# A change to a kernel

A Trainium2 kernel in raw Bass. Each change is traced through the code before it is run; then its result is given, and at the end why.

## The inputs

The reference program's inputs, by name, type and shape:

~~~text
x: float32 [3125, 256]
src: int32 [50000]
dst: int32 [50000]
edge_weight1: float32 [50000, 1]
L0_gnn_mW1: float32 [513, 256]
L0_gnn_mb1: float32 [256]
L0_gnn_ln_g: float32 [256]
L0_gnn_ln_b: float32 [256]
L0_gnn_mW2: float32 [256, 256]
L0_gnn_mb2: float32 [256]
L0_gnn_uW1: float32 [512, 256]
L0_gnn_ub1: float32 [256]
L0_gnn_uW2: float32 [256, 256]
L0_gnn_ub2: float32 [256]
L0_mix_Wqkv: float32 [1536, 256]
L0_mix_Wout: float32 [256, 512]
L0_mix_bout: float32 [256]
L0_ffn_gamma: float32 [256]
L0_ffn_beta: float32 [256]
L0_ffn_Wr: float32 [256, 8]
L0_ffn_br: float32 [8]
L0_ffn_W1: float32 [8, 256, 512]
L0_ffn_b1: float32 [8, 512]
L0_ffn_W2: float32 [8, 512, 256]
L0_ffn_b2: float32 [8, 256]
~~~

## The kernel

This version passes the check below. Parts that the changes do not touch are left out, as marked.

~~~python
import concourse.bass as bass
from concourse import mybir
from contextlib import ExitStack
F32 = mybir.dt.float32
F32R = mybir.dt.float32r
F16 = mybir.dt.float16
BF16 = mybir.dt.bfloat16
I32 = mybir.dt.int32
U32 = mybir.dt.uint32
U16 = mybir.dt.uint16
ALU = mybir.AluOpType
ACT = mybir.ActivationFunctionType
AX = mybir.AxisListType
# ... lines 14 to 16 left out
class Steps:
    def __init__(self, engine, semaphore):
        self.engine, self.semaphore, self.count, self.turns = engine, semaphore, 0, None
    def did(self, instruction):
        instruction.then_inc(self.semaphore, 1)
        self.count += 1
    def join(self):
        self.engine.wait_ge(self.semaphore, self.count if self.turns is None else self.turns + self.count)
# ... lines 25 to 28 left out
        self.turns, self.count = None, self.start + self.per_turn * trips
def gps_layer(nc, x, src, dst, edge_weight1, mW1, mb1, ln_g, ln_b, mW2, mb2, uW1, ub1, uW2, ub2,
              Wqkv, Wout, bout, gamma, beta, Wr, br, W1, b1, W2, b2, out):
    N, D = x.shape
    E = src.shape[0]
    NP = 125
    NB = N // NP
    EC = E // NP
# ... lines 37 to 39 left out
    G = 2
    UE = 128 * G
    TURN = 10
    CHUNK = 4
    GC = 25
    GP = (GC + 1) // 2
    FIELDS = 3
    LAG = 0
    NEAR = 5
    PIECES = 6
    GROUPS = EC // GC
# ... lines 51 to 60 stand in the diff
    NQ = Wqkv.shape[0] // 3
    HEADS = NQ // HD
    QC = NQ // 128
    NE, _, HID = W1.shape
    HC = HID // 128
    TOPK = 2
    SLOT_TILES = (TOPK * N + NE * 127) // 128
# ... lines 68 to 73 stand in the diff
    row_list = nc.dram_tensor("row_list", [TILES * 128], F16).ap()
    weight_rows = nc.dram_tensor("weight_rows", [2, TILES * 128], F32).ap()
# ... lines 76 to 78 left out
    with ctx:
        def sem(name):
            return ctx.enter_context(nc.semaphore(name))
        base = (nc.sbuf_base + 31) // 32 * 32
        place, size_of, filled, cursor = {}, {}, {}, [base]
        def region(name, size):
            place[name], size_of[name], filled[name] = cursor[0], size, 0
            cursor[0] += (size + 31) // 32 * 32
        def at(name, shape, dt, owner, byte=0):
            return nc.alloc_sbuf_tensor_at(name, shape, dt, offset=place[owner] + byte)
# ... lines 89 to 99 left out
        region("res", NODE)
        region("blocks", NODE)
        assert KD * 128 == D
        region("turned", NODE)
        region("src_hi", NODE)
        region("src_lo", NODE)
# ... lines 106 to 112 stand in the diff
        xn = at("xn_t", [128, ROWS_AHEAD, D], F32, "work", 10240)
        xnT_lo = at("xnT_lo_t", [128, NB, KD, 128], F32R, "blocks")
        agg = at("agg_t", [128, NB, D], F32, "blocks")
# ... lines 116 to 118 left out
        src_lo = at("src_lo_t", [128, NB, D], F32R, "src_lo")
        recs = at("recs_t", [128, TILES, 2], F32, "edges")
# ... lines 121 to 124 left out
        def first_use(name, shape, dt, owner="blocks"):
            t = at(name, shape, dt, owner, early[0])
            early[0] += nbytes(shape, dt)
            return t
# ... lines 129 to 132 left out
        run_of = at("run_of_t", [32, RUN_ROWS], F32, "src_lo", 8192)
# ... lines 134 to 139 left out
        count_f, cum_f = (first_use(n, [32, EC], F32, "turned") for n in ("count_f_t", "cum_f_t"))
        from_f = first_use("from_f_t", [32, EC], F32, "turned")
        from_i, from_j = (at(n, [32, EC], I32, "work", 8256 + 1600 * i) for i, n in enumerate(("from_i_t", "from_j_t")))
        from_h = at("from_h_t", [32, 2, EC], F16, "work", 11456)
        assert early[0] <= NODE
        early[0] = 24736
        group_n, group_k, group_o, group_d, group_c, first_k = (
            first_use(n, [32, GROUPS], F32, "src_lo")
# ... lines 148 to 162 stand in the diff
            sorting[0] += nbytes(shape, dt)
            assert sorting[0] <= NODE + 8192
# ... lines 165 to 192 left out
        hot = at("hot_t", [128, 2, G, 128], F32, "work", 20480)
# ... lines 194 to 198 left out
        msg2 = at("msg2_t", [128, 2, G, D], F32, "work", 30720)
# ... lines 200 to 222 left out
        BATCH = 5
# ... lines 224 to 235 left out
        w2_lo = at("w2_lo_t", [128, KD, D], F32R, "weights", filled["weights"] + 2048)
        woutT = w("woutT", [128, QC, D])
        mixP = w("mixP", [128, QC, D])
        uw1_sb = at("uw1_sb", [128, KD, D], F32, "weights", filled["weights"] - 4 * QC * D)
        mixP_byte = filled["weights"] - 4 * QC * D
        k_n.append(at("k_n2", [128, NQ], F32, "weights", mixP_byte))
        mixG_hi = w("mixG_hi", [128, KD, D], F32R)
        uw2_sb = w("uw2_sb", [128, KD, D])
# ... lines 244 to 250 stand in the diff
        bw_cut = s("bw_cut", [4, D], F32R)
        bw_sel = s("bw_sel", [4, 128], F32R)
# ... lines 253 to 255 left out
        x_sum = at("x_sum", [128, NB], F32, "edges", 5376)
        x_mean = at("x_mean", [128, NB], F32, "edges", 5504)
        x_sq = at("x_sq", [128, NB], F32, "edges", 5632)
# ... lines 259 to 270 left out
        eps_col = s("eps_col", [128, 1])
        stats = s("stats", [128, NB, 6])
# ... lines 273 to 279 stand in the diff
        lb_bc = at("lb_bc_t", [128, KD, 128], F32, "work", 17408)
        shift = at("shift_t", [128, D], F32, "work", 18432)
        beta_bc = at("beta_bc_t", [128, KD, 128], F32, "work", 14336)
        chunk_to = s("chunk_to", [128, GROUPS, RUNS], I32)
# ... lines 284 to 288 left out
        minus_half = s("minus_half", [128, 4])
        eps_sum = s("eps_sum", [128, 2 * G])
# ... lines 291 to 300 stand in the diff
        nw_y = e("nw_y", [128, TURN, G])
        nw_b = e("nw_b", [128, TURN, G])
        nw_v = e("nw_v", [128, 2, G])
        est_pairs = est[:].rearrange("p t j f -> p t (j f)")
        row_n = at("row_n", [128, NE], F32, "edges", 1600)
        row_0 = at("row_0", [128, NE], F32, "edges", 1632)
        hot_k = at("hot_k", [128, NE, KT], F32, "edges")
        hot_p = at("hot_p", [128, NE, KT], F32, "edges", 3200)
        logits = at("logits", [128, NB, NE], F32, "edges", 4800)
        top_v = at("top_v", [128, NB, NE], F32, "edges", 5600)
        top_e = at("top_e", [128, NB, 8], U32, "edges", 6400)
        top_f = inside("top_f", [128, TOPK, NB], F32, "late")
        slot_i = inside("slot_i", [128, TOPK, NB], I32, "late")
        slot_f = inside("slot_f", [128, TOPK, NB], F32, "late")
        wgt = inside("wgt", [128, TOPK, NB], F32, "late")
        wtmp = inside("wtmp", [128, NB], F32, "late")
        nbias = at("nbias", [128, NB], F32, "edges", 1696)
        e_cum = inside("e_cum", [128, NE], F32, "late")
        e_cnt = inside("e_cnt", [128, NE], F32, "late")
        e_int = inside("e_int", [128, NE], I32, "late")
# ... lines 321 to 335 left out
        def bank(b, n=512, rows=128, first=0):
            return ps[0:rows, b, first:first + n]
# ... lines 338 to 341 left out
        dve_step, act_step, pool_step = sem("dve_step"), sem("act_step"), sem("pool_step")
        wT_ps, wT_sb = sem("wT_ps"), sem("wT_sb")
        src_in, onehot_ok, place_ps, placed, prep_ps, prep_ok = (sem(n) for n in (
# ... lines 345 to 362 left out
        assert sum(len(TILES_OF[g]) for g in range(GROUPS)) == NB
# ... lines 364 to 374 left out
        msg1T_ps, msg1T_sb, msg1T_lo_sb, msg2_ps, msg2_sb, sum_ps, sum_sb = (sem(n) for n in (
# ... lines 376 to 378 left out
        var2_ok, sd2_ok, rstd2_ok, xm_ok, x2T_ps, x2T_sb, logit_ps = (sem(n) for n in (
            "var2_ok", "sd2_ok", "rstd2_ok", "xm_ok", "x2T_ps", "x2T_sb", "logit_ps"))
# ... lines 381 to 383 left out
        token_ok, xm_out, total_in, list_ok, list_read, rows_ok = (sem(n) for n in (
            "token_ok", "xm_out", "total_in", "list_ok", "list_read", "rows_ok"))
# ... lines 386 to 406 left out
        def here(m, count):
            return not isinstance(m, int) or 0 <= m < count
# ... lines 409 to 416 left out
        def after(engine, semaphore, count):
            if not isinstance(count, int) or count > 0:
                engine.wait_ge(semaphore, count)
        def registers(engine, table, first, count, largest):
            _, values = nc.values_load_multi_w_load_instructions(
# ... lines 422 to 441 stand in the diff
                    if isinstance(n, int):
                        low, high = max(first, 0), min(first + 4, SLOT_TILES)
                    else:
                        low, high = first, first + 4
                    if isinstance(n, int) and high <= low:
                        continue
                    count = high - low if isinstance(n, int) else 4
                    skip = low - first if isinstance(n, int) else 0
# ... lines 450 to 454 left out
        block = ctx.enter_context(nc.Block())
        @block.sync
        def _(sp):
# ... lines 458 to 465 left out
            for k in range(KD):
# ... lines 467 to 473 stand in the diff
                sp.dma_start(bw[2 * half:2 * half + 1, :], mb1.rearrange("(a n) -> a n", a=1)).then_inc(bw_in, 16)
                sp.dma_start(bw[2 * half + 1:2 * half + 2, :], mW1[2 * D:2 * D + 1, :]).then_inc(bw_in, 16)
            sp.dma_start(w2c_raw[:], mW2.rearrange("(k p) n -> p k n", p=128)).then_inc(small_in, 16)
            with nc.allow_non_contiguous_dma("vectors of 256 values, one value a partition"):
# ... lines 478 to 485 left out
            def load_table():
                sp.wait_ge(scattered, 16 * GROUPS * RUNS)
# ... lines 488 to 498 left out
            sp.wait_ge(chunk_ok, GROUPS)
            sp.wait_ge(chunk_ps, GROUPS)
            sp.wait_ge(zeros_out, 16)
            sp.wait_ge(total_zero, 16)
            for h, part in enumerate((src_hi, src_lo)):
                for row in range(NP, HR):
                    sp.dma_start(part[row:row + 1].bitcast(F32), bw_cut[2 * h + 1:2 * h + 2, :].bitcast(F32).unsqueeze(1)
                                 .broadcast_to([1, NB, D])).then_inc(bw_in, 16)
# ... lines 507 to 519 left out
            for h, m in enumerate(range(0, UNITS, NEAR)):
                some = min(NEAR, UNITS - m)
                if h >= 2:
                    sp.wait_ge(hotT_sb, m - NEAR)
                sp.dma_start(near_rows[h % 2][:, 0:some, :].rearrange("p k e -> p (k e)"),
                             row_list[m * UE:(m + some) * UE].partition_broadcast(128)).then_inc(near_in[h % 2], 16)
                if h >= 2:
                    sp.wait_ge(pre_ps, m - NEAR)
# ... lines 528 to 563 left out
        @block.gpsimd
        def _(pool):
            st = Steps(pool, pool_step)
            st.did(pool.memset(pick_h[:], 0.0))
# ... lines 568 to 574 stand in the diff
            pool.memset(zero_chunks[:], 0.0).then_inc(fills, 1)
            st.did(pool.memset(edge_h[:, :, :, GC:2 * GP], 0.0))
            st.join()
            pool.affine_select(out=ident[:], in_=ident[:], compare_op=ALU.not_equal, fill=1.0, base=0,
                               pattern=[[-1, 128]], channel_multiplier=1).then_inc(consts, 1)
            pool.affine_select(out=earlier[:], in_=ones[:], compare_op=ALU.is_gt, fill=0.0, base=0,
                               pattern=[[1, 128]], channel_multiplier=-1).then_inc(consts, 1)
            st.did(pool.affine_select(out=sel_f[:], in_=ones[0:4, :], compare_op=ALU.not_equal, fill=0.0, base=-1,
# ... lines 583 to 590 left out
            pool.iota(row_col[:], [[0, 1]], base=1, channel_multiplier=1,
                      allow_small_or_imprecise_dtypes=True).then_inc(consts, 1)
            one_h = pool.memset(earlier_h[:], 1.0)
            st.did(one_h)
            st.did(pool.iota(pairs_f[:], [[1, 128], [0, 2]], channel_multiplier=0,
                             allow_small_or_imprecise_dtypes=True))
            st.did(pool.memset(half_col[:], 0.5))
# ... lines 598 to 604 stand in the diff
            st.did(pool.affine_select(out=backward[:], in_=ident[0:32, 0:32], compare_op=ALU.not_equal, fill=-1.0, base=-1,
                                      pattern=[[1, 32]], channel_multiplier=-1))
            pool.affine_select(out=group_c[:], in_=group_c[:], compare_op=ALU.is_ge, fill=0.0, base=-NB,
                               pattern=[[0, GROUPS]], channel_multiplier=1).then_inc(sort_consts, 1)
            pool.iota(run_of[:], [[1, RUN_ROWS]], channel_multiplier=0,
                      allow_small_or_imprecise_dtypes=True).then_inc(sort_consts, 1)
            pool.iota(run_row[:], [[128, RUNS]], channel_multiplier=1,
                      allow_small_or_imprecise_dtypes=True).then_inc(sort_consts, 1)
# ... lines 613 to 617 left out
            pool.affine_select(out=earlier_h[:], in_=earlier_h[:], compare_op=ALU.is_ge, fill=1.0, base=NP,
                               pattern=[[0, 128]], channel_multiplier=-1).then_inc(sort_consts, 1)
# ... lines 620 to 662 left out
            def gather(k):
                for j in range(G):
                    pool.indirect_dma_start(
                        out=msg1[:, k, j, :], out_offset=None, in_=dst_table,
                        in_offset=bass.IndirectOffsetOnAxis(stage_idx[:, G * k + j:G * k + j + 1], 0)).then_inc(row_in[k], 16)
# ... lines 668 to 681 left out
            pool.memset(agg[:], 0.0).then_inc(fills, 1)
# ... lines 683 to 693 left out
            pool.iota(token[:], [[0, TOPK], [1, NB]], base=1, channel_multiplier=NB,
                      allow_small_or_imprecise_dtypes=True).then_inc(token_ok, 1)
            pool.iota(spare_row[:], [[0, 1]], base=N + 1, channel_multiplier=1,
                      allow_small_or_imprecise_dtypes=True).then_inc(token_ok, 1)
# ... lines 698 to 709 left out
            def fetch(n):
                if n < SLOT_TILES:
                    after(pool, sxT_ps, n - 3)
                    pool.indirect_dma_start(
                        out=slot_x[n % 4][:], out_offset=None, in_=xm_table,
                        in_offset=bass.IndirectOffsetOnAxis(from_row[:, n:n + 1], 0)).then_inc(slot_in[n % 4], 16)
# ... lines 716 to 729 left out
        def _(pe):
# ... lines 731 to 733 left out
            for b in range(NB):
                pe.wait_ge(onehot_ok, b + 1)
                m = pe.matmul(bank(6, EC, rows=NB), pick_h[0:NP, NB - 1 - b:2 * NB - 1 - b], onehot[0:NP, b, :],
                              start=(b == 0), stop=(b == NB - 1))
            m.then_inc(prep_ps, 1)
            pe.wait_ge(consts, N_CONST)
            pe.wait_ge(prep_ok, CHUNKS_OK)
# ... lines 741 to 747 stand in the diff
                    m = turn(bank(4 - 2 * c + q // 4, 128, first=q % 4 * 128), wkv_nat[:, q, c * 128:c * 128 + 128], 128)
                m.then_inc(wT_ps, 1)
            pe.wait_ge(sort_consts, N_SORT)
            pe.wait_ge(from_in, 32)
            for b in range(NB):
                if b >= 4:
                    pe.wait_ge(placed, b - 3)
                pe.matmul(bank(b % 4, EC, rows=NP), earlier_h[0:HR, 0:NP], onehot[0:HR, b, :], start=True, stop=True)\
                  .then_inc(place_ps, 1)
                if b == 3:
                    pe.wait_ge(prep_ok, RUNS_D_OK)
# ... lines 759 to 765 stand in the diff
            for c in range(KD):
                turn_kv(c)
# ... lines 768 to 784 left out
            pe.wait_ge(prep_ok, UNITS_OK)
# ... lines 786 to 813 left out
            pe.wait_ge(sort_ok, GROUPS)
# ... lines 815 to 819 left out
            pe.wait_ge(prep_ok, UNITS_OK)
# ... lines 821 to 828 left out
            for t in range(NB):
                b = 2 + 2 * (t % 2)
                if t == 0:
                    pe.wait_ge(sort_ok, GROUPS)
                    pe.wait_ge(chunk_ok, GROUPS)
# ... lines 834 to 906 left out
            blk = {}
            def edge_step(n, k, turn_weights):
                late, kl = n - LAG, (k - LAG) % TURN
# ... lines 910 to 919 left out
                if here(m_, UNITS):
                    pe.wait_ge(msg1T_sb, m_ + 1)
                    after(pe, msg2_sb, m_ - 1)
                    o = [bank(5 + (kl + 1) % 2, D, first=j * D) for j in range(G)]
                    part = lambda t, j, c: t[:, (kl + 1) % 2, c * UE + j * 128:c * UE + j * 128 + 128]
                    for j in range(G):
# ... lines 926 to 928 left out
                        if j == 0:
                            pe.wait_ge(msg1T_lo_sb, m_ + 1)
# ... lines 931 to 938 stand in the diff
                        pe.wait_ge(weights_in[k // NEAR], turn_weights)
                    after(pe, pre_sb, n - 1)
# ... lines 941 to 957 stand in the diff
            with pe.Fori(FROM, UNITS // TURN - 1) as i:
                for k in range(TURN):
                    edge_step(TURN * i + k, k, 16 * i + 16)
            for n in range(PEEL, LAST):
# ... lines 962 to 968 stand in the diff
                for k in range(KD):
                    for i, t in enumerate(CH[c]):
                        m = turn(bank(k, NP, first=i * NP), agg[0:NP, t, k * 128:k * 128 + 128], NP)
# ... lines 972 to 1030 left out
            def slots_step(n, k):
# ... lines 1032 to 1044 left out
                if here(m_, SLOT_TILES):
                    pe.wait_ge(slot_in[(k + 2) % 4], 16 * ((m_ - (k + 2) % 4) // 4) + 16 if isinstance(m_, int)
# ... lines 1047 to 1073 left out
        def stage_dst(act, t):
# ... lines 1075 to 1077 left out
            act.activation(dst_stage[t % 2][0:NP, :], bank(6 + t % 2, D, rows=NP), ACT.Copy).then_inc(dst_sb, 1)
        @block.scalar
        def _(act):
            A = act.activation
            act.wait_ge(prep_ok, FROM_OK)
# ... lines 1083 to 1102 left out
            act.wait_ge(prep_ok, BOUNDS_OK)
            def reach(g):
# ... lines 1105 to 1107 left out
                A(reached_f[0:NB + 1], run_of[0:NB + 1], ACT.Sign, bias=group_o[0:NB + 1, g:g + 1]).then_inc(act_step, 1)
# ... lines 1109 to 1139 left out
            act.wait_ge(sort_ps, GROUPS)
            act.wait_ge(chunk_ps, GROUPS)
            act.wait_ge(zeros_out, 16)
            act.wait_ge(total_zero, 16)
            for t in range(NB):
                act.wait_ge(tab_ps, t + 1)
                A(src_hi[0:NP, t, :], bank(SRC_BANK[t % 4], D, rows=NP), ACT.Copy).then_inc(src_hi_ok, 1)
# ... lines 1147 to 1163 left out
            act.wait_ge(scattered, 16 * GROUPS * RUNS)
# ... lines 1165 to 1186 left out
            def edge_step(n, k, turn_rows):
                late, kl = n - LAG, (k - LAG) % TURN
                m_ = late - 6
                if here(m_, UNITS):
                    act.wait_ge(msg1T_ps, m_ + 1)
                    after(act, msg2_ps, m_ - 1)
                    A(msg1T_hi[:, kl % 2], bank(3 + kl % 2), ACT.Copy, bias=1.0 / ROOT_D).then_inc(msg1T_sb, 1)
                m_ = late - 5
                kk = (kl - 5) % TURN
                if here(m_, UNITS):
                    act.wait_ge(rstd_ok, m_ // 2 + 1 if isinstance(m_, int) else pairs + (k - LAG - 5) // 2 + 1)
# ... lines 1198 to 1306 left out
        def _(dve):
            st = Steps(dve, dve_step)
            def step(ins):
                st.did(ins)
                st.join()
            R = slice(0, NP)
            B, C = slice(0, NB), slice(0, NB + 1)
# ... lines 1314 to 1321 left out
            for b in range(NB):
                dve.tensor_scalar(onehot[R, b, :], blk_h[R], float(b), None, ALU.is_equal).then_inc(onehot_ok, 1)
            dve.wait_ge(prep_ps, COUNTS_PS)
            dve.wait_ge(sort_consts, N_SORT)
            step(dve.tensor_copy(count_f[B], bank(6, EC, rows=NB)))
            step(dve.tensor_tensor_scan(cum_f[B], count_f[B], count_f[B], 0.0, ALU.add, ALU.bypass))
            by_group = lambda t: t[B].rearrange("p (g c) -> p g c", c=GC)
            step(dve.tensor_tensor(count_f[B], cum_f[B], count_f[B], ALU.subtract))
            step(dve.tensor_tensor(group_n[B], by_group(cum_f)[:, :, GC - 1], by_group(count_f)[:, :, 0], ALU.subtract))
            step(dve.tensor_scalar(group_i[B], group_n[B], float(CHUNK - 1), None, ALU.add))
# ... lines 1332 to 1342 stand in the diff
            dve.wait_ge(prep_ps, STARTS_PS)
            starts = bank(7, GROUPS, rows=NB + 1, first=320)
            step(dve.scalar_tensor_tensor(group_d[B], starts[B], float(CHUNK), by_group(count_f)[:, :, 0], ALU.mult, ALU.subtract))
            step(dve.tensor_tensor(by_group(from_f), by_group(count_f),
                                   group_d[B].unsqueeze(2).broadcast_to([NB, GROUPS, GC]), ALU.add))
            step(dve.tensor_copy(from_i[B], from_f[B]))
            step(dve.tensor_scalar(from_j[B], from_i[B], 6, None, ALU.logical_shift_right))
            st.did(dve.tensor_copy(from_h[B, 0], from_j[B]))
            step(dve.tensor_scalar(from_i[B], from_i[B], 63, None, ALU.bitwise_and))
            step(dve.tensor_copy(from_h[B, 1], from_i[B]))
            dve.tensor_copy(nw_t[B, 0, 0:1], from_f[B, 0:1]).then_inc(prep_ok, 1)
            dve.wait_ge(prep_ok, FROM_OK)
# ... lines 1355 to 1365 stand in the diff
            st.did(dve.tensor_scalar(place_j[R], dst_i[R], 6, 6, ALU.logical_shift_right, ALU.logical_shift_left))
            st.did(dve.tensor_copy(edge(w1_h), by_col(d2_f)))
# ... lines 1368 to 1376 left out
            for b in range(NB):
                dve.wait_ge(place_ps, b + 1)
                after(dve, placed, b)
                dve.copy_predicated(place_f[R], onehot[R, b, :].bitcast(U16), bank(b % 4, EC, rows=NP)).then_inc(placed, 1)
                if b == 4:
                    dve.wait_ge(prep_ps, RUNS_D_PS)
                    step(dve.tensor_copy(group_i[C], bank(7, GROUPS, rows=NB + 1, first=352)))
                    step(dve.tensor_scalar(group_j[C], group_i[C], 255, None, ALU.bitwise_and))
                    step(dve.tensor_tensor(group_i[C], group_i[C], group_j[C], ALU.subtract))
                    st.did(dve.tensor_copy(group_h[C, :, 0], group_i[C]))
# ... lines 1387 to 1393 stand in the diff
            step(dve.tensor_scalar(place_j[R], place_i[R], 2, 127, ALU.logical_shift_right, ALU.bitwise_and))
            step(dve.tensor_copy(edge(lane_h), by_col(place_j)))
            step(dve.tensor_scalar(place_j[R], place_i[R], 9, 2, ALU.logical_shift_right, ALU.logical_shift_left))
            step(dve.tensor_scalar(place_i[R], place_i[R], CHUNK - 1, None, ALU.bitwise_and))
# ... lines 1398 to 1411 left out
            for g in range(GROUPS):
# ... lines 1413 to 1423 left out
                if g == 1:
# ... lines 1425 to 1427 left out
                    dve.tensor_tensor(res_shift[R], x_mean[R], rstd[R], ALU.mult).then_inc(scale_ok, 1)
# ... lines 1429 to 1456 left out
            for t in range(NB):
# ... lines 1458 to 1470 left out
                dve.tensor_tensor(k_n[t % 3][R].rearrange("p (h d) -> p h d", d=HD),
                                  ps[R, b, :].rearrange("p (h d) -> p h d", d=HD),
                                  kv_rs[R].unsqueeze(2).broadcast_to([NP, HEADS, HD]), ALU.mult).then_inc(kn_ok, 1)
                st.did(dve.tensor_tensor(res[R, t, :], res[R, t, :], bias_bc[R, :], ALU.add))
                if t == 1:
# ... lines 1476 to 1485 left out
                    dve.memset(nw_t[:], 0.0).then_inc(wrg_ok, 1)
                if t == 7:
                    dve.wait_ge(router_ps, 1)
                    step(dve.tensor_tensor(shift[:], bank(7, D), mb2_bc[:], ALU.add))
                    for k in range(KD):
                        st.did(dve.scalar_tensor_tensor(w2c[:, k, :], shift[:], 1.0 / D, w2c[:, k, :], ALU.mult, ALU.add))
                    step(dve.tensor_scalar(cum[:, 0:NE], bank(7, NE, first=256), -1.0 / D, None, ALU.mult))
                    for k in range(KD):
                        st.did(dve.tensor_tensor(wrc[:, k, :], wrc[:, k, :], cum[:, 0:NE], ALU.add))
                    st.did(dve.tensor_tensor(logit0[:], bank(7, NE, first=288), br_bc[:], ALU.add))
# ... lines 1496 to 1509 stand in the diff
                    dve.tensor_tensor(uw1x_lo[:], uw1x_sb[:], uw1x_hi[:].bitcast(F32), ALU.subtract)\
# ... lines 1511 to 1514 left out
            st.did(dve.tensor_copy(pair(k_n[0][0:HD, :])[:, :, 0:HD], pair(bank(6, rows=HD))[:, :, 0:HD]))
            st.did(dve.tensor_copy(pair(k_n[0][HD:128, :])[:, :, HD:128], pair(ps[HD:128, 6, :])[:, :, HD:128]))
            st.join()
            dve.memset(nw_t[:], 0.0).then_inc(diag_ok, 1)
# ... lines 1519 to 1522 left out
            for c in range(KD):
                dve.wait_ge(mixG_sb, c + 1)
                dve.scalar_tensor_tensor(mixG_lo[:, c, :], bank(2 + c, D), 1.0 / N, mixG_hi[:, c, :].bitcast(F32),
                                         ALU.mult, ALU.subtract).then_inc(w_lo_ok, 1)
            for t in range(NB):
                dve.wait_ge(mixed_ps, t + 1)
                dve.tensor_tensor(res[R, t, :], res[R, t, :], bank(t % 2, D, rows=NP), ALU.add).then_inc(mixed_ok, 1)
            blk = {}
            def edge_step(n, k, turn, turn_near, turn_rows):
                m_ = n + 1
                kk = (k + 1) % TURN
                if here(m_, UNITS):
                    if kk % NEAR == 0:
                        dve.wait_ge(near_in[kk // NEAR], turn_near)
# ... lines 1537 to 1542 left out
                if pair_on:
                    slot = (k - 4) % TURN
                    dve.wait_ge(pow_ok, m_ // 2 + 1 if isinstance(m_, int) else pairs + (k - 4) // 2 + 1)
                    dve.scalar_tensor_tensor(shifts, est[:, slot:slot + 2, :, 1], -1.0, nw_y[:, slot:slot + 2, :],
                                             ALU.mult, ALU.mult).then_inc(rstd_ok, 1)
                if k == 0:
                    unpack_blocks(mybir.EngineType.DVE, blk, turn)
# ... lines 1550 to 1566 stand in the diff
                    dve.wait_ge(msg1_sb, m_ + 1)
                    dve.bn_stats(est_pairs[:, kk, :], msg1[:, kk].rearrange("p j n -> p n j")).then_inc(spread_ok, 1)
                if here(n, UNITS):
# ... lines 1570 to 1574 left out
                if here(m_, UNITS):
                    after(dve, sum_ps, m_ - 1)
                    rows = recs[:, bass.ds(G * m_, G), 1:2]
                    dve.tensor_tensor(hot[:, (k + 1) % 2, :, 0:NP], iota[:, 1:NP + 1].unsqueeze(1).broadcast_to([128, G, NP]),
                                      rows.broadcast_to([128, G, NP]), ALU.is_equal).then_inc(hot_ready, 1)
            dve.wait_ge(mixG_sb, KD)
            step(dve.tensor_scalar(w2_hi[:], w2c[:], ROOT_D, None, ALU.mult))
            dve.scalar_tensor_tensor(w2_lo[:], w2c[:], ROOT_D, w2_hi[:].bitcast(F32), ALU.mult, ALU.subtract).then_inc(w_lo_ok, 1)
# ... lines 1583 to 1605 left out
            def raw_logits(t):
                if t >= 0:
                    dve.wait_ge(logit_ps, t + 1)
                    dve.tensor_copy(logits[R, t, :], bank(7, NE, rows=NP, first=t * NE)).then_inc(logit_ok, 1)
            def spread_of(c):
                T = slice(CH[c][0], CH[c][-1] + 1)
                st.join()
                dve.tensor_scalar(rstd[R, T], meanvar[R, T, 1], 1.0 + EPS, EPS * EPS, ALU.mult, ALU.add).then_inc(var2_ok, 1)
# ... lines 1614 to 1635 left out
            for c, blocks in enumerate(CH):
                if c + 1 < len(CH):
                    add_hidden(c + 1)
                for t in blocks:
                    raw_logits(t - 3)
                    dve.wait_ge(upd_ps, t + 1)
                    dve.tensor_tensor(res[R, t, :], res[R, t, :], bank(4 + t % 2, D, rows=NP), ALU.add).then_inc(x2_ok, 1)
# ... lines 1643 to 1678 left out
            dve.tensor_copy(nw_t[R, 0, 0:1], row_n[R, 0:1]).then_inc(hotk_ok, 1)
# ... lines 1680 to 1706 left out
            for g in range(KT // BATCH):
                if g >= 2:
                    dve.wait_ge(list_read, g - 1)
                C = slice(BATCH * g, BATCH * g + BATCH)
# ... lines 1711 to 1716 left out
                for v, value in enumerate((token, wgt_m)):
                    dve.tensor_tensor(tile_val[R, g % 2, :, v], tile_hot[R, g % 2], wide(value, SLOT_TILES), ALU.mult)                       .then_inc(list_ok, 1)
# ... lines 1719 to 1741 left out
            def slots_step(n, k):
# ... lines 1743 to 1758 left out
                if here(m_, SLOT_TILES):
                    if k == 0:
                        dve.wait_ge(sz_sb, m_)
                        some = min(4, SLOT_TILES + 2 - n) if isinstance(n, int) else 4
                        dve.tensor_copy(gate_now[:, 0:some], gate[:, bass.ds(n, some)]).then_inc(gate_ok, 1)
# ... lines 1764 to 1804 left out
~~~

## The check

Each version is built for the chip and then run in the instruction-level simulator with its race detector on. The run must end, and the outputs must be finite and agree with the reference within bounds. A version can fail by a data race, a semaphore race, a deadlock, NaN or inf, wrong values, a read of memory that it has not written, or a refusal by the build. The simulator fills memory that was never written with NaN and refuses most reads of bytes that still belong to an earlier tile. The race detector takes semaphore waits and drains, with what follows from them, as order. Queue order serves between TensorE's matmuls and transposes, except in the row-tile case below; on another engine it does not order a compute instruction's write after an earlier compute instruction's read, whatever the distance. It also counts as data races, when nothing orders them, two engines on one PSUM bank and 32-partition quadrant, reads included; two matmuls from different row tiles of one tiling mode into one bank and quadrant; and two Pool instructions in which different Q7 cores both read or both write the same 16 partitions, the cores being counted from each operand's start partition. A wait on an engine's compute instruction covers its earlier compute instructions. Most reads of SBUF or PSUM bytes last written under another tensor's name are refused, padding included.

## Change 1, to the kernel above

~~~diff
--- before.py
+++ after.py
@@ -51,10 +51,10 @@
     RUNS = -(-(NP * GC + NB * (CHUNK - 1)) // (CHUNK * 128))
     RUN_ROWS = 128 * RUNS
     PLACES = RUNS * CHUNK
-    UNIT_CHUNKS = UE // CHUNK
-    UNITS = ((E + NB * GROUPS * (CHUNK - 1)) // CHUNK + NB * (UNIT_CHUNKS - 1)) // UNIT_CHUNKS
-    TILES = UNITS * G
-    CHUNKS = UNITS * UNIT_CHUNKS
+    TILE_CHUNKS = 128 // CHUNK
+    TILES = ((E + NB * GROUPS * (CHUNK - 1)) // CHUNK + NB * (TILE_CHUNKS - 1)) // TILE_CHUNKS
+    UNITS = TILES // G
+    CHUNKS = TILES * TILE_CHUNKS
     LOADS = 4
     LT = TILES // LOADS
     HD = 64
@@ -68,6 +68,7 @@
     KT = TOPK * NB
     HR = NP + 2
     assert EC % GC == 0 and TILES % LOADS == 0 and LT <= 128 and CHUNK * RUN_ROWS <= 4096 and NP + 2 <= 128
+    assert TILES == UNITS * G and UNITS % 2 == 0 and TILES <= RUN_ROWS
     assert NP * NB == N and NP * EC == E and SLOT_TILES % 2 == 0 and D == 256
     dst_table = nc.dram_tensor("dst_table", [N, D], F32).ap()
     sorted_edges = nc.dram_tensor("sorted_edges", [2 * CHUNKS + GROUPS * RUN_ROWS, FIELDS * CHUNK], F32).ap()
@@ -106,7 +107,7 @@
         region("edges", TILES * 16 + 128)
         region("work", 34 * 1024)
         region("weights", 32 * 1024)
-        region("small", 9920)
+        region("small", 10208)
         ctx.enter_context(nc.sbuf_tensor("arena", [128, (cursor[0] - base) // 4], F32))
         res = at("res_t", [128, NB, D], F32, "res")
         ROWS_AHEAD = 4
@@ -148,15 +149,16 @@
             for n in ("group_n_t", "group_k_t", "group_o_t", "group_d_t", "group_c_t", "first_k_t"))
         group_i, group_j = (first_use(n, [32, GROUPS], I32, "src_lo") for n in ("group_i_t", "group_j_t"))
         group_h = first_use("group_h_t", [32, GROUPS, 2], BF16, "src_lo")
-        unit_n = first_use("unit_n_t", [32, 1], F32, "src_lo")
-        unit_i = first_use("unit_i_t", [32, 1], I32, "src_lo")
-        unit_e = first_use("unit_e_t", [32, 1], F32, "src_lo")
+        tile_n = first_use("tile_n_t", [32, 1], F32, "src_lo")
+        tile_i = first_use("tile_i_t", [32, 1], I32, "src_lo")
+        tile_end = first_use("tile_end_t", [32, 1], F32, "src_lo")
         half_col = first_use("half_col_t", [32, 1], F32, "src_lo")
         assert early[0] <= NODE
         earlier_h = at("earlier_h_t", [128, 128], F16, "src_lo", 16384)
         pick_h = at("pick_h_t", [128, 2 * NB - 1], F16, "src_lo", 16640)
-        unit_le = at("unit_le_t", [32, UNITS], F32, "src_lo", 14336)
-        backward = at("backward_t", [32, 32], F32, "src_lo", 15360)
+        tile_le = at("tile_le_t", [32, TILES], F32, "src_lo", 14336)
+        backward = at("backward_t", [32, 32], F32, "src_lo", 13824)
+        assert 14336 + 4 * TILES <= 16384
         sorting = [0]
         def sort_use(name, shape, dt):
             t = at(name, shape, dt, "src_hi", sorting[0])
@@ -244,7 +246,7 @@
         place["late"], size_of["late"], filled["late"] = place["blocks"] + 40960, 2 * NODE - 40960, 0
         s = lambda n, sh, t=F32: inside(n, sh, t, "small")
         ident = s("ident", [128, 128])
-        iota = s("iota", [128, 256])
+        iota = s("iota", [128, 128])
         earlier = s("earlier", [128, 128])
         ones = s("ones", [128, 128])
         bw = s("bw", [4, D])
@@ -273,7 +275,7 @@
         meanvar = s("meanvar", [128, NB, 2])
         rstd = s("rstd", [128, NB])
         cum = s("cum", [128, NB])
-        unit_blk = s("unit_blk", [1, UNITS], I32)
+        tile_blk = s("tile_blk", [1, TILES], I32)
         kv_ss = s("kv_ss", [128, 2 * HEADS])
         kv_rs = s("kv_rs", [128, HEADS])
         wmean = at("wmean", [128, KD * 2 * HEADS], F32, "work", 15360)
@@ -291,10 +293,12 @@
         stage_idx = s("stage_idx", [128, G * TURN], I32)
         nw_t = s("nw_t", [128, 2, G])
         TURNS = -(-(UNITS + 9) // TURN) + 1
-        unit_f = at("unit_f_t", [1, TURNS, TURN], F32, "weights", 4096)
-        word_f = at("word_f_t", [1, TURNS, 3], F32, "edges", 6144)
-        words = at("words_t", [1, TURNS, 3], I32, "edges", 6464)
-        assert TURNS * TURN * 4 <= 1024 and TURNS * 12 <= 320
+        WORDS = TURN * G // 4
+        tile_b = at("tile_b_t", [1, TURNS, WORDS, 4], F32, "weights", 4096)
+        word_f = at("word_f_t", [1, TURNS, WORDS], F32, "edges", 5952)
+        words = at("words_t", [1, TURNS, WORDS], I32, "edges", 6432)
+        assert TURNS * TURN * G * 4 <= 2048 and TURNS * WORDS * 4 <= 480 and WORDS * 4 == TURN * G
+        assert TILES * 8 + NEAR * UE * 2 <= 5952 and 6912 <= size_of["edges"]
         place["w2c_raw"], size_of["w2c_raw"], filled["w2c_raw"] = place["weights"] + 4096, 2048, 0
         e = lambda n, sh, t=F32: inside(n, sh, t, "w2c_raw")
         est = e("est", [128, TURN, G, 3])
@@ -422,20 +426,21 @@
                 table[0:1, bass.ds(first, count)], engines=[engine], min_val=0, max_val=largest,
                 skip_runtime_bounds_check_because="the table is written with a minimum against its largest index")
             return values
-        def load_blocks(engine, blk, first, k, count):
-            if isinstance(first, int):
-                skip = max(0, -first)
-                first, k, count = first + skip, k + skip, min(count - skip, UNITS - first - skip)
+        def load_blocks(engine, blk, n, k, count):
+            if isinstance(n, int):
+                count = min(count, UNITS - n)
                 if count <= 0:
                     return
-            blk.update(zip(range(k, k + count), registers(engine, unit_blk, first, count, NB - 1)))
+            values = registers(engine, tile_blk, n * G, count * G, NB - 1)
+            for q, v in enumerate(values):
+                blk[k + q // G, q % G] = v
         def unpack_blocks(engine, blk, i):
-            packed = registers(engine, words[:].rearrange("a t w -> a (t w)"), 3 * i, 3, NB * 64 ** 3)
-            for w, (first, count) in enumerate(((0, 4), (4, 3), (7, 3))):
-                for q in range(count):
-                    blk[first + q] = nc.s_assert_within(
-                        (packed[w] >> 6 * q) & 63 if q else packed[w] & 63, 0, NB - 1,
-                        skip_runtime_bounds_check_because="each word is put together of block numbers below its largest")
+            packed = registers(engine, words[:].rearrange("a t w -> a (t w)"), WORDS * i, WORDS, NB * 64 ** 3)
+            for q in range(TURN * G):
+                w, first = packed[q // 4], q % 4
+                blk[q // G, q % G] = nc.s_assert_within(
+                    (w >> 6 * first) & 63 if first else w & 63, 0, NB - 1,
+                    skip_runtime_bounds_check_because="each word is put together of block numbers below its largest")
         def load_experts(engine, ex, n, k):
             if k == 0:
                 for name, first in (("wide", n), ("late", n - 2)):
@@ -467,7 +472,7 @@
                 sp.dma_start(mw1_sb[:, k], mW1[0:2 * D, :].rearrange("(a k p) n -> k p a n", a=2, p=128)[k])\
                   .then_inc(mw1_in, 16)
             sp.wait_ge(fills, N_FILL)
-            sp.dma_start(sorted_edges[0:CHUNKS].rearrange("(p a b) f -> p a (b f)", p=128, a=8),
+            sp.dma_start(sorted_edges[0:CHUNKS].rearrange("c f -> (c f)").rearrange("(p a b) -> p a b", p=128, a=8),
                          zero_chunks[:].unsqueeze(1).broadcast_to([128, 8, CHUNKS * FIELDS * CHUNK // 128 // 8]))\
               .then_inc(zeros_out, 16)
             for half in range(2):
@@ -568,7 +573,7 @@
             st.join()
             pool.affine_select(out=pick_h[:], in_=pick_h[:], compare_op=ALU.not_equal, fill=1.0, base=1 - NB,
                                pattern=[[1, 2 * NB - 1]], channel_multiplier=0).then_inc(sort_consts, 1)
-            st.did(pool.iota(iota[:], [[1, 256]], channel_multiplier=0, allow_small_or_imprecise_dtypes=True))
+            st.did(pool.iota(iota[:], [[1, 128]], channel_multiplier=0, allow_small_or_imprecise_dtypes=True))
             st.did(pool.memset(ident[:], 0.0))
             st.did(pool.memset(ones[:], 1.0))
             st.did(pool.memset(eps_col[:], EPS))
@@ -598,7 +603,7 @@
             st.did(pool.iota(group_c[:], [[RUN_ROWS, GROUPS]], base=CHUNKS, channel_multiplier=0,
                              allow_small_or_imprecise_dtypes=True))
             st.did(pool.memset(group_k[:], 0.0))
-            st.did(pool.memset(unit_n[:], 0.0))
+            st.did(pool.memset(tile_n[:], 0.0))
             st.join()
             st.did(pool.affine_select(out=earlier_h[:], in_=earlier_h[:], compare_op=ALU.is_gt, fill=0.0, base=0,
                                       pattern=[[1, 128]], channel_multiplier=-1))
@@ -741,7 +746,7 @@
             pe.matmul(bank(7, GROUPS, rows=NB + 1, first=320), earlier[0:NB, 0:NB + 1], group_k[0:NB, :],
                       start=True, stop=True).then_inc(prep_ps, 1)
             pe.wait_ge(prep_ok, UNITS_N_OK)
-            pe.matmul(bank(6, 1, rows=NB + 1, first=EC), earlier[0:NB, 0:NB + 1], unit_n[0:NB, :],
+            pe.matmul(bank(6, 1, rows=NB + 1, first=EC), earlier[0:NB, 0:NB + 1], tile_n[0:NB, :],
                       start=True, stop=True).then_inc(prep_ps, 1)
             def turn_kv(c):
                 for q in range(2 * QC):
@@ -759,7 +764,7 @@
                     pe.matmul(bank(7, GROUPS, rows=NB + 1, first=352), backward[0:NB + 1, 0:NB + 1],
                               group_d[0:NB + 1, :], start=True, stop=True).then_inc(prep_ps, 1)
                     pe.wait_ge(prep_ok, UNITS_LE_OK)
-                    pe.matmul(bank(6, UNITS, rows=1), ones[0:NB, 0:1], unit_le[0:NB, :], start=True, stop=True)\
+                    pe.matmul(bank(6, TILES, rows=1), ones[0:NB, 0:1], tile_le[0:NB, :], start=True, stop=True)\
                       .then_inc(prep_ps, 1)
             pe.wait_ge(placed, NB)
             pe.wait_ge(wmix_in, 48)
@@ -931,8 +936,8 @@
                         for c in range(KD):
                             m = pe.matmul(o[j], part(msg1T_lo, j, c), w2_hi[:, c, :], start=False, stop=(c == KD - 1))
                     m.then_inc(msg2_ps, 1)
-                if k in (0, 4, 7):
-                    load_blocks(mybir.EngineType.PE, blk, n, k, 4 if k == 0 else 3)
+                if k % 2 == 0:
+                    load_blocks(mybir.EngineType.PE, blk, n, k, 2)
                 if here(n, UNITS):
                     pe.wait_ge(hotT_sb, n + 1)
                     if k % NEAR == 0:
@@ -941,17 +946,17 @@
                     for j in range(G):
                         for first, table in ((True, src_hi), (False, src_lo)):
                             m = pe.matmul(bank(1 + k % 2, D, first=j * D), hotT[0:HR, k, j * 128:j * 128 + 128],
-                                          table[0:HR, bass.ts(blk[k], 1), :].rearrange("p a n -> p (a n)"),
+                                          table[0:HR, bass.ts(blk[k, j], 1), :].rearrange("p a n -> p (a n)"),
                                           start=first, stop=not first)
                     m.then_inc(pre_ps, 1)
                 m_ = late - 8
                 if here(m_, UNITS):
                     pe.wait_ge(msg2_sb, m_ + 1)
                     pe.wait_ge(hot_ready, m_ + 1)
-                    after(pe, sum_sb, m_ - 1)
+                    after(pe, sum_sb, m_ * G - G)
                     for j in range(G):
-                        m = pe.matmul(bank(7 * (kl % 2), D, rows=NP), hot[:, kl % 2, j, 0:NP], msg2[:, kl % 2, j, :],
-                                      start=(j == 0), stop=(j == G - 1))
+                        m = pe.matmul(bank(7 * (kl % 2), D, rows=NP, first=j * D), hot[:, kl % 2, j, 0:NP], msg2[:, kl % 2, j, :],
+                                      start=True, stop=True)
                     m.then_inc(sum_ps, 1)
             for n in range(FROM * TURN):
                 edge_step(n, n % TURN, 16 * (n // TURN) + 16)
@@ -962,7 +967,7 @@
                 edge_step(n, n % TURN, 16 * (n // TURN) + 16)
             pe.wait_ge(upd_w_in, 48)
             pe.wait_ge(logit0_ok, 1)
-            pe.wait_ge(sum_sb, UNITS)
+            pe.wait_ge(sum_sb, TILES)
             def turn_sums(c):
                 if c >= 1:
                     pe.wait_ge(aggT_sb, c)
@@ -1332,11 +1337,11 @@
             step(dve.tensor_scalar(group_i[B], group_i[B], 2, None, ALU.logical_shift_right))
             step(dve.tensor_copy(group_k[B], group_i[B]))
             dve.tensor_copy(nw_t[B, 0, 0:1], group_k[B, 0:1]).then_inc(prep_ok, 1)
-            step(dve.tensor_reduce(unit_n[B], group_k[B], AX.X, ALU.add))
-            step(dve.tensor_scalar(unit_i[B], unit_n[B], float(UNIT_CHUNKS - 1), None, ALU.add))
-            step(dve.tensor_scalar(unit_i[B], unit_i[B], 6, None, ALU.logical_shift_right))
-            step(dve.tensor_copy(unit_n[B], unit_i[B]))
-            dve.tensor_copy(nw_t[B, 0, 0:1], unit_n[B]).then_inc(prep_ok, 1)
+            step(dve.tensor_reduce(tile_n[B], group_k[B], AX.X, ALU.add))
+            step(dve.tensor_scalar(tile_i[B], tile_n[B], float(TILE_CHUNKS - 1), None, ALU.add))
+            step(dve.tensor_scalar(tile_i[B], tile_i[B], 5, None, ALU.logical_shift_right))
+            step(dve.tensor_copy(tile_n[B], tile_i[B]))
+            dve.tensor_copy(nw_t[B, 0, 0:1], tile_n[B]).then_inc(prep_ok, 1)
             step(dve.tensor_tensor_scan(first_k[B], group_k[B], group_k[B], 0.0, ALU.add, ALU.bypass))
             step(dve.tensor_tensor(first_k[B], first_k[B], group_k[B], ALU.subtract))
             step(dve.tensor_tensor(group_c[B], group_c[B], first_k[B], ALU.add))
@@ -1355,11 +1360,11 @@
             st.did(dve.tensor_scalar(group_o[C], starts, -1.0, 0.5, ALU.mult, ALU.add))
             step(dve.tensor_tensor(group_c[C], group_c[C], starts, ALU.subtract))
             dve.wait_ge(prep_ps, FIRST_PS)
-            units = bank(6, 1, rows=NB + 1, first=EC)
-            dve.scalar_tensor_tensor(group_d[C], units.broadcast_to([NB + 1, GROUPS]), float(UNIT_CHUNKS), group_c[C],
+            tiles = bank(6, 1, rows=NB + 1, first=EC)
+            dve.scalar_tensor_tensor(group_d[C], tiles.broadcast_to([NB + 1, GROUPS]), float(TILE_CHUNKS), group_c[C],
                                      ALU.mult, ALU.add).then_inc(prep_ok, 1)
-            step(dve.tensor_tensor(unit_e[B], units[B], unit_n[B], ALU.add))
-            dve.tensor_scalar(unit_le[B], iota[B, 0:UNITS], unit_e[B], None, ALU.is_ge).then_inc(prep_ok, 1)
+            step(dve.tensor_tensor(tile_end[B], tiles[B], tile_n[B], ALU.add))
+            dve.tensor_scalar(tile_le[B], run_of[B, 0:TILES], tile_end[B], None, ALU.is_ge).then_inc(prep_ok, 1)
             dve.wait_ge(edges_in, 32)
             dve.wait_ge(sort_consts, N_SORT)
             st.did(dve.tensor_scalar(place_i[R], dst_i[R], 63, None, ALU.bitwise_and))
@@ -1387,7 +1392,7 @@
                     step(dve.tensor_copy(group_h[C, :, 1], group_j[C]))
                     dve.tensor_copy(nw_t[C, 0, 0:1], group_i[C, 0:1]).then_inc(prep_ok, 1)
                     dve.wait_ge(prep_ps, UNITS_PS)
-                    step(dve.tensor_scalar(unit_blk[:], bank(6, UNITS, rows=1), float(NB - 1), None, ALU.min))
+                    step(dve.tensor_scalar(tile_blk[:], bank(6, TILES, rows=1), float(NB - 1), None, ALU.min))
                     dve.memset(nw_t[:], 1.0).then_inc(prep_ok, 1)
             dve.wait_ge(placed, NB)
             step(dve.tensor_copy(place_i[R], place_f[R]))
@@ -1496,14 +1501,11 @@
                     st.join()
                     dve.memset(nw_t[:], 0.0).then_inc(logit0_ok, 1)
                 if t == 12:
-                    step(dve.memset(unit_f[:], 0.0))
-                    step(dve.tensor_copy(unit_f[:].rearrange("a t q -> a (t q)")[:, 9:9 + UNITS], unit_blk[:]))
-                    at_unit = lambda q: unit_f[:, :, q]
-                    for w, (first, count) in enumerate(((0, 4), (4, 3), (7, 3))):
-                        step(dve.scalar_tensor_tensor(word_f[:, :, w], at_unit(first + count - 1), 64.0, at_unit(first + count - 2),
-                                                      ALU.mult, ALU.add))
-                        for q in range(first + count - 3, first - 1, -1):
-                            step(dve.scalar_tensor_tensor(word_f[:, :, w], word_f[:, :, w], 64.0, at_unit(q), ALU.mult, ALU.add))
+                    step(dve.memset(tile_b[:], 0.0))
+                    step(dve.tensor_copy(tile_b[:].rearrange("a t w q -> a (t w q)")[:, 9 * G:9 * G + TILES], tile_blk[:]))
+                    step(dve.scalar_tensor_tensor(word_f[:], tile_b[:, :, :, 3], 64.0, tile_b[:, :, :, 2], ALU.mult, ALU.add))
+                    for q in (1, 0):
+                        step(dve.scalar_tensor_tensor(word_f[:], word_f[:], 64.0, tile_b[:, :, :, q], ALU.mult, ALU.add))
                     step(dve.tensor_copy(words[:], word_f[:]))
                 if t == 16:
                     dve.wait_ge(w_hi_ok, UW1_HI)
@@ -1550,17 +1552,21 @@
                 m_ = n - 9
                 if isinstance(m_, int) and m_ == 0:
                     dve.wait_ge(fills, SUMS)
+                def add_sums(j):
+                    after(dve, sum_sb, (n - 9) * G + j)
+                    a = agg[0:NP, bass.ts(blk[k, j], 1), :].rearrange("p a n -> p (a n)")
+                    dve.tensor_tensor(a, a, bank(7 * ((k + 1) % 2), D, rows=NP, first=j * D), ALU.add).then_inc(sum_sb, 1)
                 if here(m_, UNITS):
                     dve.wait_ge(sum_ps, m_ + 1)
-                    after(dve, sum_sb, m_)
-                    a = agg[0:NP, bass.ts(blk[k], 1), :].rearrange("p a n -> p (a n)")
-                    dve.tensor_tensor(a, a, bank(7 * ((k + 1) % 2), D, rows=NP), ALU.add).then_inc(sum_sb, 1)
+                    add_sums(0)
                 m_ = n - 6
                 if here(m_, UNITS):
                     dve.wait_ge(msg1T_sb, m_ + 1)
                     after(dve, msg2_ps, m_ - 1)
                     dve.scalar_tensor_tensor(msg1T_lo[:, k % 2], bank(3 + k % 2), 1.0 / ROOT_D, msg1T_hi[:, k % 2].bitcast(F32),
                                              ALU.add, ALU.subtract).then_inc(msg1T_lo_sb, 1)
+                if here(n - 9, UNITS):
+                    add_sums(1)
                 m_ = n - 1
                 kk = (k - 1) % TURN
                 if here(m_, UNITS):
~~~

### Trace

1. Hunks in order.
- Constants: chunks are rounded per 128-edge tile; TILES, UNITS and CHUNKS change, with new asserts.
- `small` grows to 10208; `edges` follows TILES.
- `tile_n/i/end`, `tile_le` and `backward` take new names or bytes in `src_lo`.
- `iota` is halved; `tile_blk` replaces `unit_blk`.
- `tile_b`, `word_f` and `words` hold five words a turn.
- `load_blocks` and `unpack_blocks` give a block per (unit, j).
- The zeroing DMA is flattened.
- Pool `iota` and `tile_n` fills are adjusted.
- PE prep matmuls target bank 6, now TILES columns wide.
- Edge step: blocks come per j, sums use two halves of bank 0/7, and `sum_sb` counts tiles.
- DVE: shift 5, the compare against `run_of`, the packing, and `add_sums(0)` and `add_sums(1)`.

2. Sizes. `NE` = 8 fits `row_n` at 1600 and `row_0` at 1632. `hot_k` below 1600 allows NB of at most 25. `early[0] = 24736` with `assert early[0] <= NODE` needs NODE above that, and `[128, NB, D]` F32 gives 25600 for NB = 25. The 1600-byte step of `from_i` suggests EC = 400, so E = 50000 and GROUPS = 16. RUNS = ceil(3200/512) = 7 and RUN_ROWS = 896. Old: (12800 + 1575)//64 = 224 units, 448 tiles. New: (12800 + 775)//32 = 424 tiles, UNITS = 212, CHUNKS = 13568. Asserts: 424 % 4 = 0, LT = 106, 212 is even, and 424 <= 896. All hold. Rounding each block up adds at most 31 chunks, so 424 tiles are enough.

3. Packing sizes. TURNS = ceil(221/10) + 1 = 24. `tile_b` takes 24*20*4 = 1920 <= 2048. `word_f` takes 24*5*4 = 480, from 5952 to 6432, and `words` ends at 6912. The region is 424*16 + 128 = 6912. The near rows end at 3392 + 2560 = 5952. Every new assert holds, several exactly.

4. Does everything else placed in `edges` still fit in 6912? It was 7296. `top_e` is `[128, NB, 8]` U32 at 6400, so it is 800 bytes and ends at 7200. It now runs 288 bytes past the region, into `work` bytes 0 to 287, through the entries of blocks 16 to 24. No assert covers it, and `at` checks no size. The arena still contains the bytes, so nothing is out of bounds. Whether a `work` tensor is live there during routing depends on omitted lines. `msg1` (TURN*G*D*4 = 20480 bytes) fits below `hot` at 20480 and is probably the owner at 0 in the edge phase. It is dead once `sum_sb` reaches TILES. The users of that spot in the update and expert phases are not printed. This stays open as the main risk.

5. `small`. `iota` gives back 512 bytes. `tile_blk` takes 1696 against 896, so the net is +288, and 9920 + 288 = 10208. `edges` shrank by 384, so the arena shrinks.

6. Does a reader need `iota` beyond 127? The printed readers take 1 to NP = 125. `tile_le` uses `run_of` with base 0 up to 423, and DVE has waited for `sort_consts`, which that iota increments. `tile_end` = exclusive start + count, and counting the ends at or below a tile number gives the block.

7. `src_lo` bytes. `run_of` is 8192 to 11776, `backward` 13824 to 13952, `tile_le` 14336 to 16032, and `earlier_h` starts at 16384. These are disjoint. Lines 134 to 139 are unseen, so another tenant near 13824 cannot be excluded.

8. Bank 6. The tile matmul writes columns 0 to 423, over column 400, which holds the tile starts. The readers of column 400 are `group_d` and `tile_end`. Both precede the `tile_le` increment, and PE waits `UNITS_LE_OK`. The wait on that later DVE instruction covers them. 424 fp32 columns fit one bank.

9. Zero DMA. 13568*12 = 162816, divided by 128 is 1272, divided by 8 is 159. The source broadcast is [128, 8, 159], which matches. The flattening is needed because 13568/1024 is not whole.

10. PE blocks. At even k, `registers(..., n * G, count * G)` reads four entries: k = 0 gives tiles 0 to 3 and fills (0,0), (0,1), (1,0), (1,1). At n = 210 the count is min(2, 2), so tiles 420 to 423. At n = 212 it returns. `tile_blk` is written before the `prep_ok` increment that PE waits for under `UNITS_OK`.

11. DVE words. The flat place is 18 + tile. At step n = 10i + k the unit is n - 9, and its flat place is 18 + 2(n - 9) + j = 20i + 2k + j, exactly `q = 2k + j`. At n = 9: word 4, shifts 12 and 18. At n = 220 the flat index is 440, tile 422. The largest word, 24*(64^3 + 64^2 + 64 + 1), is about 6.4 million, below 2^24, so fp32 is exact. Each packing step joins before the next. Register pressure rises from three packed words to five; the Trainium skill does not say what allocation permits.

12. `tile_b` over `w2c_raw`'s bytes. The printed `est`, `nw_y`, `nw_b` and `nw_v` occupy about 416 bytes, already under the old 1000-byte tensor. The extension to 1920 bytes meets no further tensor whose placement is printed.

13. Do two `start=True` matmuls into one bank lose j = 0? PSUM — Partial Sum Buffer says the first flag clears bits, not data, over bank and quadrants. The first group is complete, so columns 0 to 255 survive and columns 256 to 511 are overwritten. Nothing accumulates.

14. Sum counts. DVE for unit 0 waits `sum_ps` 1; add 0 needs no wait; add 1 waits `sum_sb` >= 1, so two adds to the same block of `agg` are ordered. Unit 1 waits 2, then 3. PE for unit 2 waits 2*2 - 2 = 2, which is unit 0 complete, before bank reuse. Middle unit 100 waits 198, units 0 to 98. The last unit leaves 424, and PE waits `TILES`. The parities agree: PE writes at step n - 1, bank `7*((k-1)%2)`, and DVE reads `7*((k+1)%2)`. No engine pair shares a live bank.

15. Can `add_sums(1)` behind the `msg1T_sb` wait form a cycle? PE step n needs unit n - 10, done in DVE step n - 1. That DVE step waits for `msg1T_sb` of unit n - 7 and `msg2_ps` of unit n - 9. ACT gives the former in its step n - 1, and PE the latter in step n - 2, since it issues msg2 of unit n - 7 at step n. Neither depends on PE step n, so no cycle appears. `msg1T_lo` between the adds touches banks 3 and 4 only.

16. Trip counts. The loop ends at turn 20 and the peeled steps take the rest. The near loads end with m = 210 and some = 2. 212 is even, so the pairs close.

17. Weighing. The arithmetic of tiles, blocks, banks and semaphores closes. The riskiest new access is `agg` by the second add, closed by `after(dve, sum_sb, (n - 9) * G + j)`. The overrun of `top_e` into `work` is real, but does harm only if unseen tensors live there while it is in use; a race or foreign read would then come first. The forecast leans narrowly to a pass.

Verdict before the run: it passes the check (chance of passing: 57 in 100).

### Result

The version failed with a data race.

~~~text
RaceCondition: Single-core race (core 0)
WRITE(top_e_251) without proper synchronization with prior op READ(xm_t_142) that updates None to 16, but this WRITE only waited on None >= 0. The prior op is SDMA packets on SWDGE queue 0 (qPoolDynamic) engines 0,1,2,3,4,5,6,7,8,9,10,11,12,13,14,15 (#536 on engine 0).
Prior Instruction I-1514 :  PL DMACopy wait:S[xm_ok]>=5 out=[dt.float32@xm_table_set:[[6400, 125], [1, 1280]]] in=[dt.float32@xm_t_142_set:[[6400, 125], [1, 1280]]] queue=qPoolDynamic mode=Copy oob_is_err=True cce_op=AluOpType.bypass single_packet=False ant_dge_precooked=False  update:S[xm_out]+=16
Current Instruction I-13195 : DVE MaxIndex wait:S[dve_step]>=346 out=[dt.uint32@top_e_251_set+128:[[200, 125], [1, 8]]] in=[dt.float32@top_v_250_set+128:[[200, 125], [1, 8]], dt.float32@logits_249_set+128:[[200, 125], [1, 8]]]  update:S[dve_step]++1
~~~

## Trying a fix

Step 4 found this: `top_e_251` at element offset 128 is block 16, byte 6400 + 512 = 6912, where `edges` now ends. The write meets the pool DMA's read of `xm_t_142`, likely in `work`. The repair needs 800 bytes inside `edges`; the second half of `hot_p`, likely written later, serves.

~~~diff
--- before.py
+++ after.py
@@ -313,5 +313,6 @@
         logits = at("logits", [128, NB, NE], F32, "edges", 4800)
         top_v = at("top_v", [128, NB, NE], F32, "edges", 5600)
-        top_e = at("top_e", [128, NB, 8], U32, "edges", 6400)
+        top_e = at("top_e", [128, NB, 8], U32, "edges", 4000)
+        assert 4000 + NB * 8 * 4 <= 4800 and 5600 + NB * NE * 4 <= size_of["edges"]
         top_f = inside("top_f", [128, TOPK, NB], F32, "late")
         slot_i = inside("slot_i", [128, TOPK, NB], I32, "late")
~~~

Bytes 4000 to 4800 lie inside `edges`, below `logits`, so `top_e` no longer reaches `xm_t`, and the arena does not grow. The near rows there are dead by then, as they must be for `logits`. The risk is `hot_p`: its writes are not printed, and they must follow the last read of `top_e`. A prefix over the expert choices likely needs `top_f`, hence all of `top_e`, first. Another unseen tenant remains possible, so a pass is likely but not sure. Chance of passing: 80 in 100.

The patched version passed the check.

The run confirms that `top_e` at 4000 meets no conflicting access that the check sees; it was not run on a chip. The patch cures the spill, adds no wait and no bytes, and keeps the whole change. That `hot_p` is written only after the last read of `top_e` was guessed from left-out lines; the pass supports it without showing the order. `top_e` and `hot_p` may no longer be live together. The added assert was not tested alone.

## Why change 1 failed

The deciding rule is in DMA: Bandwidth & Descriptors: only the full completion count shows that a DMA is done, and DVE waited on no such count. Before the change the old region's 96 spare bytes held `top_e` clear of `work`, so the two needed no wait.

A chip has the same unordered overwrite and could store expert numbers as values of `xm_t`. Whether the DMA would still be reading so late is not run.

The trace in hindsight. Step 4 found the spill and then let it go. It offered `msg1` as probable owner of `work` byte 0, a guess from sizes, and called it dead by then. Step 17 said the overrun "does harm only if unseen tensors live there" and leaned to a pass.

What was printed spoke more strongly. The new `6912 <= size_of["edges"]` bounds only `words`. Nothing printed orders `top_e` against every tenant of `work` bytes 0 to 287, while `xm_ok` and `xm_out` hint at a DMA stage near the routing. The exact tenant is not printed, so the pair could not be named, but the weight of a certain spill should have ruled the forecast. The patched version kept the smaller region and moved only `top_e`, so the rest of the trace's arithmetic was not what failed.

Step 16 has the loop end "at turn 20"; the bound printed is `UNITS // TURN - 1`, 20, beside `FROM`, and whether it is reached is not shown.

To carry over. When a change shrinks a region whose size follows a count, recompute the end of every tensor placed in it at a fixed byte, not only those its new asserts name, and treat an end past the region as a fault unless printed waits or drains, with what follows from them, put its whole use before or after that of every tensor of the next region on those bytes.
